# First version of the DLRM tower: on-chip one-hot lookup for the small tables, indirect gathers for the large ones, pair products and a three-layer MLP, hand-synchronised across five engines

A Trainium2 kernel in raw Bass, reviewed for correctness before it was run.

## The reference

~~~python
import numpy as np
import jax
import jax.numpy as jnp
def _softmax(x, axis=-1):
    return jax.nn.softmax(x, axis=axis)
def _gelu(x):
    return jax.nn.gelu(x, approximate=True)
def _silu(x):
    return jax.nn.silu(x)
def _sigmoid(x):
    return jax.nn.sigmoid(x)
def _layernorm(x, axis=-1, eps=1e-05):
    m = jnp.mean(x, axis=axis, keepdims=True)
    v = jnp.var(x, axis=axis, keepdims=True)
    return (x - m) / jnp.sqrt(v + eps)
def _scatter_add(tgt, idx, src, axis=0):
    return tgt.at[idx].add(src)
def _segment_sum(src, seg, n):
    return jax.ops.segment_sum(src, seg, n)
kernel_name = 'mk_dlrm_tower_d1_rec_r8_a3cba7'
def setup_inputs(seed: int=0):
    np.random.seed(seed)
    _w = jnp.asarray
    def _rec_inputs():
        import jax
        import jax.numpy as jnp
        _tk = jax.random.key(seed)
        dense_ctx = jax.random.normal(jax.random.fold_in(_tk, 190), (2048, 16), jnp.float32)
        ids = jnp.stack([jax.random.randint(jax.random.fold_in(_tk, 200 + f), (2048,), 0, v, jnp.int32) for f, v in enumerate([1000, 12500, 125000, 1250, 12500, 1250, 1250, 1000, 1000, 1250, 12500, 1250, 125000, 1000, 125000, 1000, 1250, 1250, 1000, 1000, 1000, 1250, 1250, 12500, 1000, 1250, 1000, 1000, 12500, 12500, 1000, 1250])], axis=1)
        tbl_0 = 0.05 * jax.random.normal(jax.random.fold_in(_tk, 500 + 0), (1000, 64), jnp.float32)
        tbl_1 = 0.05 * jax.random.normal(jax.random.fold_in(_tk, 500 + 1), (12500, 64), jnp.float32)
        tbl_2 = 0.05 * jax.random.normal(jax.random.fold_in(_tk, 500 + 2), (125000, 64), jnp.float32)
        tbl_3 = 0.05 * jax.random.normal(jax.random.fold_in(_tk, 500 + 3), (1250, 64), jnp.float32)
        tbl_4 = 0.05 * jax.random.normal(jax.random.fold_in(_tk, 500 + 4), (12500, 64), jnp.float32)
        tbl_5 = 0.05 * jax.random.normal(jax.random.fold_in(_tk, 500 + 5), (1250, 64), jnp.float32)
        tbl_6 = 0.05 * jax.random.normal(jax.random.fold_in(_tk, 500 + 6), (1250, 64), jnp.float32)
        tbl_7 = 0.05 * jax.random.normal(jax.random.fold_in(_tk, 500 + 7), (1000, 64), jnp.float32)
        tbl_8 = 0.05 * jax.random.normal(jax.random.fold_in(_tk, 500 + 8), (1000, 64), jnp.float32)
        tbl_9 = 0.05 * jax.random.normal(jax.random.fold_in(_tk, 500 + 9), (1250, 64), jnp.float32)
        tbl_10 = 0.05 * jax.random.normal(jax.random.fold_in(_tk, 500 + 10), (12500, 64), jnp.float32)
        tbl_11 = 0.05 * jax.random.normal(jax.random.fold_in(_tk, 500 + 11), (1250, 64), jnp.float32)
        tbl_12 = 0.05 * jax.random.normal(jax.random.fold_in(_tk, 500 + 12), (125000, 64), jnp.float32)
        tbl_13 = 0.05 * jax.random.normal(jax.random.fold_in(_tk, 500 + 13), (1000, 64), jnp.float32)
        tbl_14 = 0.05 * jax.random.normal(jax.random.fold_in(_tk, 500 + 14), (125000, 64), jnp.float32)
        tbl_15 = 0.05 * jax.random.normal(jax.random.fold_in(_tk, 500 + 15), (1000, 64), jnp.float32)
        tbl_16 = 0.05 * jax.random.normal(jax.random.fold_in(_tk, 500 + 16), (1250, 64), jnp.float32)
        tbl_17 = 0.05 * jax.random.normal(jax.random.fold_in(_tk, 500 + 17), (1250, 64), jnp.float32)
        tbl_18 = 0.05 * jax.random.normal(jax.random.fold_in(_tk, 500 + 18), (1000, 64), jnp.float32)
        tbl_19 = 0.05 * jax.random.normal(jax.random.fold_in(_tk, 500 + 19), (1000, 64), jnp.float32)
        tbl_20 = 0.05 * jax.random.normal(jax.random.fold_in(_tk, 500 + 20), (1000, 64), jnp.float32)
        tbl_21 = 0.05 * jax.random.normal(jax.random.fold_in(_tk, 500 + 21), (1250, 64), jnp.float32)
        tbl_22 = 0.05 * jax.random.normal(jax.random.fold_in(_tk, 500 + 22), (1250, 64), jnp.float32)
        tbl_23 = 0.05 * jax.random.normal(jax.random.fold_in(_tk, 500 + 23), (12500, 64), jnp.float32)
        tbl_24 = 0.05 * jax.random.normal(jax.random.fold_in(_tk, 500 + 24), (1000, 64), jnp.float32)
        tbl_25 = 0.05 * jax.random.normal(jax.random.fold_in(_tk, 500 + 25), (1250, 64), jnp.float32)
        tbl_26 = 0.05 * jax.random.normal(jax.random.fold_in(_tk, 500 + 26), (1000, 64), jnp.float32)
        tbl_27 = 0.05 * jax.random.normal(jax.random.fold_in(_tk, 500 + 27), (1000, 64), jnp.float32)
        tbl_28 = 0.05 * jax.random.normal(jax.random.fold_in(_tk, 500 + 28), (12500, 64), jnp.float32)
        tbl_29 = 0.05 * jax.random.normal(jax.random.fold_in(_tk, 500 + 29), (12500, 64), jnp.float32)
        tbl_30 = 0.05 * jax.random.normal(jax.random.fold_in(_tk, 500 + 30), (1000, 64), jnp.float32)
        tbl_31 = 0.05 * jax.random.normal(jax.random.fold_in(_tk, 500 + 31), (1250, 64), jnp.float32)
        _rk = jax.random.fold_in(_tk, 7)
        W_top1 = 0.0441942 * jax.random.normal(jax.random.fold_in(_tk, 801), (512, 512), jnp.float32)
        W_top2 = 0.0441942 * jax.random.normal(jax.random.fold_in(_tk, 802), (512, 256), jnp.float32)
        W_top3 = 0.0625 * jax.random.normal(jax.random.fold_in(_tk, 803), (256, 1), jnp.float32)
        b_top1 = jnp.zeros((512,), jnp.float32)
        b_top2 = jnp.zeros((256,), jnp.float32)
        return (dense_ctx, ids, tbl_0, tbl_1, tbl_2, tbl_3, tbl_4, tbl_5, tbl_6, tbl_7, tbl_8, tbl_9, tbl_10, tbl_11, tbl_12, tbl_13, tbl_14, tbl_15, tbl_16, tbl_17, tbl_18, tbl_19, tbl_20, tbl_21, tbl_22, tbl_23, tbl_24, tbl_25, tbl_26, tbl_27, tbl_28, tbl_29, tbl_30, tbl_31, W_top1, b_top1, W_top2, b_top2, W_top3)
    dense_ctx, ids, tbl_0, tbl_1, tbl_2, tbl_3, tbl_4, tbl_5, tbl_6, tbl_7, tbl_8, tbl_9, tbl_10, tbl_11, tbl_12, tbl_13, tbl_14, tbl_15, tbl_16, tbl_17, tbl_18, tbl_19, tbl_20, tbl_21, tbl_22, tbl_23, tbl_24, tbl_25, tbl_26, tbl_27, tbl_28, tbl_29, tbl_30, tbl_31, W_top1, b_top1, W_top2, b_top2, W_top3 = _rec_inputs()
    def _L0_rec_setup():
        import jax, jax.numpy as jnp
        import numpy as np
        NUM_FIELDS = 32
        BATCH = 2048
        EMBED_DIM = 64
        _pairs = np.array([(i, j) for i in range(NUM_FIELDS - 1) for j in range(i + 1, NUM_FIELDS)], dtype=np.int32)
        ROW = jnp.asarray(_pairs[:, 0])
        COL = jnp.asarray(_pairs[:, 1])
        key = jax.random.key(seed)
        x = jax.random.normal(key, (BATCH, NUM_FIELDS, EMBED_DIM), dtype=jnp.float32)
        return {'x': x}
    _L0_rec_all = _L0_rec_setup()
    _L0_rec_in = {k: v for k, v in _L0_rec_all.items() if k in ()}
    del _L0_rec_all
    return {'dense_ctx': dense_ctx, 'ids': ids, 'tbl_0': tbl_0, 'tbl_1': tbl_1, 'tbl_2': tbl_2, 'tbl_3': tbl_3, 'tbl_4': tbl_4, 'tbl_5': tbl_5, 'tbl_6': tbl_6, 'tbl_7': tbl_7, 'tbl_8': tbl_8, 'tbl_9': tbl_9, 'tbl_10': tbl_10, 'tbl_11': tbl_11, 'tbl_12': tbl_12, 'tbl_13': tbl_13, 'tbl_14': tbl_14, 'tbl_15': tbl_15, 'tbl_16': tbl_16, 'tbl_17': tbl_17, 'tbl_18': tbl_18, 'tbl_19': tbl_19, 'tbl_20': tbl_20, 'tbl_21': tbl_21, 'tbl_22': tbl_22, 'tbl_23': tbl_23, 'tbl_24': tbl_24, 'tbl_25': tbl_25, 'tbl_26': tbl_26, 'tbl_27': tbl_27, 'tbl_28': tbl_28, 'tbl_29': tbl_29, 'tbl_30': tbl_30, 'tbl_31': tbl_31, 'W_top1': W_top1, 'b_top1': b_top1, 'W_top2': W_top2, 'b_top2': b_top2, 'W_top3': W_top3}
def reference(dense_ctx, ids, tbl_0, tbl_1, tbl_2, tbl_3, tbl_4, tbl_5, tbl_6, tbl_7, tbl_8, tbl_9, tbl_10, tbl_11, tbl_12, tbl_13, tbl_14, tbl_15, tbl_16, tbl_17, tbl_18, tbl_19, tbl_20, tbl_21, tbl_22, tbl_23, tbl_24, tbl_25, tbl_26, tbl_27, tbl_28, tbl_29, tbl_30, tbl_31, W_top1, b_top1, W_top2, b_top2, W_top3):
    import jax
    import jax.numpy as jnp
    def _L0_rec_ref(x):
        import jax, jax.numpy as jnp
        import numpy as np
        NUM_FIELDS = 32
        BATCH = 2048
        EMBED_DIM = 64
        _pairs = np.array([(i, j) for i in range(NUM_FIELDS - 1) for j in range(i + 1, NUM_FIELDS)], dtype=np.int32)
        ROW = jnp.asarray(_pairs[:, 0])
        COL = jnp.asarray(_pairs[:, 1])
        s = jnp.sum(x, axis=-1)
        return s[:, ROW] * s[:, COL]
    e = jnp.stack([tbl_0[ids[:, 0]], tbl_1[ids[:, 1]], tbl_2[ids[:, 2]], tbl_3[ids[:, 3]], tbl_4[ids[:, 4]], tbl_5[ids[:, 5]], tbl_6[ids[:, 6]], tbl_7[ids[:, 7]], tbl_8[ids[:, 8]], tbl_9[ids[:, 9]], tbl_10[ids[:, 10]], tbl_11[ids[:, 11]], tbl_12[ids[:, 12]], tbl_13[ids[:, 13]], tbl_14[ids[:, 14]], tbl_15[ids[:, 15]], tbl_16[ids[:, 16]], tbl_17[ids[:, 17]], tbl_18[ids[:, 18]], tbl_19[ids[:, 19]], tbl_20[ids[:, 20]], tbl_21[ids[:, 21]], tbl_22[ids[:, 22]], tbl_23[ids[:, 23]], tbl_24[ids[:, 24]], tbl_25[ids[:, 25]], tbl_26[ids[:, 26]], tbl_27[ids[:, 27]], tbl_28[ids[:, 28]], tbl_29[ids[:, 29]], tbl_30[ids[:, 30]], tbl_31[ids[:, 31]]], axis=1)
    z = _L0_rec_ref(e)
    z = z.reshape(z.shape[0], -1)
    h = jnp.concatenate([z, dense_ctx], axis=1)
    h = jnp.maximum(h @ W_top1 + b_top1, 0.0)
    h = jnp.maximum(h @ W_top2 + b_top2, 0.0)
    y = h @ W_top3
    return y
_drawn_inputs = setup_inputs
def setup_inputs(seed=0):
    import zlib
    import numpy as np
    out = dict(_drawn_inputs(seed))
    spreads = {'b_top1': (0.0, 0.1), 'b_top2': (0.0, 0.1)}
    factors = {}
    for name, (base, spread) in spreads.items():
        noise = np.random.default_rng([zlib.crc32(name.encode()), seed]).standard_normal(out[name].shape)
        drawn = base * np.exp(spread * noise) if base else spread * noise
        out[name] = jnp.asarray(drawn.astype(out[name].dtype))
    for name, factor in factors.items():
        out[name] = (out[name] * factor).astype(out[name].dtype)
    return out
~~~

## The kernel

A first version; none has passed the check yet.

The kernel row-sums the 23 small tables in SBUF, splits each sum into three bf16 parts, and looks them up with one-hot matmuls packed eight to a PSUM bank, in four 32-column strips. The nine large tables are fetched by indirect DMA and summed after the gather. Selection matmuls lay out all field sums and form the left and right factors of the 496 pairs, and fp32 matmuls run the MLP. Batch tiles of 256 are double-buffered, and the lookup for tile t+1 is issued inside tile t.

~~~python
from contextlib import ExitStack
import concourse.bass as bass
import numpy as np
from concourse import mybir
P = 128
BATCH, FIELDS, DIM = 2048, 32, 64
VOCAB = [1000, 12500, 125000, 1250, 12500, 1250, 1250, 1000, 1000, 1250, 12500, 1250, 125000, 1000, 125000, 1000,
         1250, 1250, 1000, 1000, 1000, 1250, 1250, 12500, 1000, 1250, 1000, 1000, 12500, 12500, 1000, 1250]
GATHERED = [f for v in (125000, 12500) for f in range(FIELDS) if VOCAB[f] == v]
SMALL = [f for v in (1250, 1000) for f in range(FIELDS) if VOCAB[f] == v]
NG, NS = len(GATHERED), len(SMALL)
DENSE = 16
PAIRS = [(i, j) for i in range(FIELDS - 1) for j in range(i + 1, FIELDS)]
H1, H2 = 512, 256
CHUNKS = BATCH // P
TILE_CHUNKS = 2
TB = TILE_CHUNKS * P
TILES = BATCH // TB
TURNS = TILES // 2
ROWS_PER_PARTITION = 10
R = ROWS_PER_PARTITION
PARTS = 3
STRIPS = 4
STRIP = P // STRIPS
PACKS = (NS + STRIPS - 1) // STRIPS
SLOTS = STRIPS * PACKS
PAIRS_OF_PACKS = PACKS // 2
PLACE = {f: n for n, f in enumerate(GATHERED + SMALL)}
SUMROWS = PARTS * FIELDS
KT = H1 // P
NT2 = H2 // P
PAIR_ROWS_LAST = len(PAIRS) - (KT - 1) * P
GATHERS = NG * TILE_CHUNKS
GROUPS = 3
PER_GROUP = GATHERS // GROUPS
BROADCASTS = 1 + STRIPS
ROUND = 12582912.0
def table_pieces(vocab):
    partitions = vocab // R
    main = partitions // 16 * 16
    return [(0, main), (main, partitions - main)]
def constants():
    import ml_dtypes
    gather_rows = np.zeros((P, PACKS, SUMROWS))
    for s in range(NS):
        g, q = divmod(s, PACKS)
        for part in range(PARTS):
            for r in range(R):
                gather_rows[g * STRIP + part * R + r, q, part * FIELDS + NG + s] = 1
    pair = np.zeros((P, KT, 2, P))
    for n, ij in enumerate(PAIRS):
        for side in range(2):
            for part in range(PARTS):
                pair[part * FIELDS + PLACE[ij[side]], n // P, side, n % P] = 1
    ones = np.concatenate([gather_rows.reshape(P, -1), pair.reshape(P, -1), np.eye(P)], axis=1)
    counters = np.zeros((P, 2), np.float32)
    counters[:, 0] = np.arange(P)
    x = np.arange(P) % STRIP
    counters[:, 1] = np.where(x < PARTS * R, x % R, -1)
    return ones.astype(ml_dtypes.bfloat16), counters
def dlrm_tower(nc, ids_rows, ids_slots, dense_t, tables, W1, b1, W2, b2, W3, ones, counters, out):
    fp32, bf16, i32 = mybir.dt.float32, mybir.dt.bfloat16, mybir.dt.int32
    ALU, ACT, AX = mybir.AluOpType, mybir.ActivationFunctionType, mybir.AxisListType
    ctx = ExitStack()
    with ctx:
        def sb(name, shape, dt):
            return ctx.enter_context(nc.sbuf_tensor(name, shape, dt))
        def pb(name):
            return ctx.enter_context(nc.psum_tensor(name, [P, 512], fp32))
        def sem(name):
            return ctx.enter_context(nc.semaphore(name))
        ones_sb = sb("ones_sb", list(ones.shape), bf16)
        sel_rows = ones_sb[:, 0:PACKS * SUMROWS].rearrange("p (q m) -> p q m", q=PACKS)
        sel_pair = ones_sb[0:SUMROWS, PACKS * SUMROWS:PACKS * SUMROWS + KT * 2 * P].rearrange(
            "p (k s m) -> p k s m", k=KT, s=2)
        ident = ones_sb[:, PACKS * SUMROWS + KT * 2 * P:]
        count_sb = sb("count_sb", [P, 2], fp32)
        block_of_p, row_of_p = count_sb[:, 0:1], count_sb[:, 1:2]
        W1_sb = sb("W1_sb", [P, KT, H1], fp32)
        W2_sb = sb("W2_sb", [P, KT, H2], fp32)
        W3_sb = sb("W3_sb", [P, NT2], fp32)
        b1_sb = sb("b1_sb", [P, KT], fp32)
        b2_sb = sb("b2_sb", [P, NT2], fp32)
        rows = sb("rows", [P, NS, R * DIM], fp32)
        sums = sb("sums", [P, SLOTS, R], fp32)
        rest = sb("rest", [P, 2, SLOTS, R], fp32)
        sum_parts = sb("sum_parts", [P, SLOTS, STRIP], bf16)
        number = sb("number", [P, SLOTS * BATCH // P], i32)
        scaled = sb("scaled", [P, SLOTS * BATCH // P], fp32)
        block = sb("block", [P, SLOTS * BATCH // P], fp32)
        block_bf = sb("block_bf", [P, SLOTS * BATCH // P], bf16)
        row_bf = sb("row_bf", [P, SLOTS * BATCH // P], bf16)
        blocks_dram = nc.dram_tensor("blocks_dram", [TILES, SLOTS * TB], bf16).ap()
        row_dram = nc.dram_tensor("row_dram", [TILES, SLOTS * TB], bf16).ap()
        block_all = sb("block_all", [P, 2, SLOTS * TB], bf16)
        row_all = sb("row_all", [P, 2, PACKS, TB], bf16)
        onehot = sb("onehot", [P, 2, SLOTS, TB], bf16)
        picked = sb("picked", [P, 2, PACKS, TB], bf16)
        index = sb("index", [P, 2, TILE_CHUNKS, FIELDS], i32)
        gathered = sb("gathered", [P, 2, GATHERS, DIM], fp32)
        gsum = sb("gsum", [P, 2, NG, TILE_CHUNKS], fp32)
        grest = sb("grest", [P, 2, 2, NG, TILE_CHUNKS], fp32)
        gparts = sb("gparts", [P, 2, TILE_CHUNKS, PARTS, FIELDS], bf16)
        sums_t = sb("sums_t", [SUMROWS, 2, TB], bf16)
        right = sb("right", [P, 2, 2, TB], fp32)
        z = sb("z", [P, 2, KT, TB], fp32)
        h1 = sb("h1", [P, KT, TB], fp32)
        h2 = sb("h2", [P, NT2, TB], fp32)
        y_all = sb("y_all", [P, CHUNKS], fp32)
        ps_look = [pb("ps_look0"), pb("ps_look1")]
        ps_s = pb("ps_s")
        ps_left, ps_right = pb("ps_left"), pb("ps_right")
        ps_h1 = [pb("ps_h1a"), pb("ps_h1b")]
        ps_h2 = pb("ps_h2")
        ps_sum = ps_s[0:SUMROWS, 0:TB]
        ps_l, ps_r = [ps_left, ps_h1[0]], [ps_right, ps_h1[1]]
        ps_second = [ps_h2[:, 0:TB], ps_h1[0][:, 0:TB]]
        ps_y = ps_h1[1][:, 0:TILE_CHUNKS]
        ids_in = sem("ids_in")
        const_in = sem("const_in")
        count_in = sem("count_in")
        weights_in = sem("weights_in")
        bias_in = sem("bias_in")
        table_in = [sem(f"table_in{q}") for q in range(PACKS)]
        blocks_found = sem("blocks_found")
        blocks_stored = sem("blocks_stored")
        broadcast_in = [sem(f"broadcast_in{b}") for b in range(2)]
        index_in = [sem(f"index_in{b}") for b in range(2)]
        dense_in = [sem(f"dense_in{b}") for b in range(2)]
        gather_in = [[sem(f"gather_in{b}{g}") for g in range(GROUPS)] for b in range(2)]
        dve_step = sem("dve_step")
        tables_split = sem("tables_split")
        onehot_built = sem("onehot_built")
        looked_up = sem("looked_up")
        row_picked = sem("row_picked")
        gather_summed = sem("gather_summed")
        gather_split = sem("gather_split")
        sums_in_psum = sem("sums_in_psum")
        sums_copied = sem("sums_copied")
        pairs_in_psum = sem("pairs_in_psum")
        right_copied = sem("right_copied")
        z_ready = sem("z_ready")
        h1_in_psum = sem("h1_in_psum")
        h1_ready = sem("h1_ready")
        h2_in_psum = sem("h2_in_psum")
        h2_ready = sem("h2_ready")
        y_in_psum = sem("y_in_psum")
        y_copied = sem("y_copied")
        out_written = sem("out_written")
        def load_tables(eng, pieces):
            for s, first, n in pieces:
                eng.dma_start(rows[first:first + n, s, :],
                              tables[SMALL[s]][first * R:(first + n) * R, :].rearrange("(p r) d -> p (r d)", r=R)
                              ).then_inc(table_in[s % PACKS], 16)
        def pieces_of_pack(q):
            return [(g * PACKS + q, *piece) for g in range(STRIPS) if g * PACKS + q < NS
                    for piece in table_pieces(VOCAB[SMALL[g * PACKS + q]])]
        table_pieces_in_order = [x for q in range(PACKS) for x in pieces_of_pack(q)]
        bl = ctx.enter_context(nc.Block())
        @bl.sync
        def _(sp):
            def load_tile(t, b):
                sp.dma_start(block_all[:, b, :],
                             blocks_dram[bass.ds(t, 1), :].broadcast_to([P, SLOTS * TB])
                             ).then_inc(broadcast_in[b], 16)
            def load_rows(t, b):
                for g in range(STRIPS):
                    sp.dma_start(row_all[g * STRIP:(g + 1) * STRIP, b, :, :].rearrange("p q n -> p (q n)"),
                                 row_dram[bass.ds(t, 1), g * PACKS * TB:(g + 1) * PACKS * TB]
                                 .broadcast_to([STRIP, PACKS * TB])).then_inc(broadcast_in[b], 16)
            def load_index(t, b):
                sp.dma_start(index[:, b, :, :], ids_rows[:, bass.ds(t * TILE_CHUNKS, TILE_CHUNKS), :]
                             ).then_inc(index_in[b], 16)
            def load_dense(t, b):
                sp.dma_start(z[PAIR_ROWS_LAST:P, b, KT - 1, :], dense_t[:, bass.ds(t * TB, TB)]
                             ).then_inc(dense_in[b], 16)
            sp.dma_start(number[:, :], ids_slots).then_inc(ids_in, 16)
            for t in range(2):
                load_index(t, t)
            sp.dma_start(count_sb[:, :], counters).then_inc(count_in, 16)
            load_tables(sp, table_pieces_in_order[0:14:2])
            sp.wait_ge(blocks_found, 2)
            sp.dma_start(blocks_dram.rearrange("t n -> (t n)").rearrange("(p x) -> p x", p=P), block_bf[:, :]
                         ).then_inc(blocks_stored, 16)
            sp.dma_start(row_dram.rearrange("t n -> (t n)").rearrange("(p x) -> p x", p=P), row_bf[:, :]
                         ).then_inc(blocks_stored, 16)
            load_tables(sp, table_pieces_in_order[14:20:2])
            sp.wait_ge(blocks_stored, 32)
            for t in range(2):
                load_tile(t, t)
                load_rows(t, t)
            load_tables(sp, table_pieces_in_order[20::2])
            for t in range(2):
                load_dense(t, t)
            with sp.Fori(0, TURNS - 1) as turn:
                for b in range(2):
                    t = turn * 2 + b
                    sp.wait_ge(onehot_built, t + 1)
                    load_tile(t + 2, b)
                    sp.wait_ge(row_picked, t * PAIRS_OF_PACKS + PAIRS_OF_PACKS)
                    load_rows(t + 2, b)
                    sp.wait_ge(gather_summed, t * GROUPS + GROUPS)
                    load_index(t + 2, b)
                    sp.wait_ge(h1_in_psum, t * 2 + 2)
                    load_dense(t + 2, b)
            sp.wait_ge(y_copied, TILES)
            sp.dma_start(out, y_all[:, :]).then_inc(out_written, 16)
            sp.wait_ge(out_written, 16)
        @bl.gpsimd
        def _(pool):
            for t in range(TILES):
                b = t % 2
                pool.wait_ge(index_in[b], 16 * (t // 2 + 1))
                for n in range(GATHERS):
                    f, c = divmod(n, TILE_CHUNKS)
                    if t >= 2 and n % PER_GROUP == 0:
                        pool.wait_ge(gather_summed, (t - 2) * GROUPS + n // PER_GROUP + 1)
                    pool.indirect_dma_start(
                        gathered[:, b, n, :], None, tables[GATHERED[f]],
                        bass.IndirectOffsetOnAxis(index[:, b, c, GATHERED[f]:GATHERED[f] + 1], 0)
                    ).then_inc(gather_in[b][n // PER_GROUP], 16)
        @bl.scalar
        def _(act):
            act.dma_start(ones_sb[:, :], ones).then_inc(const_in, 16)
            load_tables(act, table_pieces_in_order[1::2])
            act.dma_start(b1_sb[:, :], b1).then_inc(bias_in, 16)
            act.dma_start(b2_sb[:, :], b2).then_inc(bias_in, 16)
            act.dma_start(W1_sb[:, :, :], W1.rearrange("(k p) n -> p k n", p=P)).then_inc(weights_in, 16)
            act.dma_start(W2_sb[:, :, :], W2.rearrange("(k p) n -> p k n", p=P)).then_inc(weights_in, 16)
            act.dma_start(W3_sb[:, :], W3).then_inc(weights_in, 16)
            act.wait_ge(bias_in, 32)
            def tile(t, b):
                act.wait_ge(sums_in_psum, t + 1)
                act.activation(sums_t[:, b, :], ps_sum, ACT.Copy).then_inc(sums_copied, 1)
                for half in range(2):
                    act.wait_ge(pairs_in_psum, t * 2 + half + 1)
                    act.activation(right[:, half, :, :].rearrange("p k n -> p (k n)"), ps_r[half][:, :], ACT.Copy
                                   ).then_inc(right_copied, 1)
                for k in range(KT):
                    if k % 2 == 0:
                        act.wait_ge(h1_in_psum, t * 2 + k // 2 + 1)
                    act.activation(h1[:, k, :], ps_h1[k // 2][:, k % 2 * TB:(k % 2 + 1) * TB], ACT.Relu,
                                   bias=b1_sb[:, k:k + 1]).then_inc(h1_ready, 1)
                for k in range(NT2):
                    act.wait_ge(h2_in_psum, t * NT2 + k + 1)
                    act.activation(h2[:, k, :], ps_second[k], ACT.Relu,
                                   bias=b2_sb[:, k:k + 1]).then_inc(h2_ready, 1)
                act.wait_ge(y_in_psum, t + 1)
                act.activation(y_all[:, bass.ds(t * TILE_CHUNKS, TILE_CHUNKS)], ps_y, ACT.Copy
                               ).then_inc(y_copied, 1)
            with act.Fori(0, TURNS) as turn:
                for b in range(2):
                    tile(turn * 2 + b, b)
        @bl.vector
        def _(dve):
            steps = [0]
            def step(instruction, base=0):
                steps[0] += 1
                instruction.then_inc(dve_step, 1)
                dve.wait_ge(dve_step, base + steps[0])
            def split(parts, value, left, base=0):
                step(dve.tensor_copy(parts[0], value), base)
                step(dve.tensor_tensor(left[0], value, parts[0], ALU.subtract), base)
                step(dve.tensor_copy(parts[1], left[0]), base)
                step(dve.tensor_tensor(left[1], left[0], parts[1], ALU.subtract), base)
                return dve.tensor_copy(parts[2], left[1])
            def build_onehot(t, b, arrivals):
                dve.wait_ge(broadcast_in[b], arrivals)
                dve.tensor_scalar(onehot[:, b, :, :].rearrange("p s n -> p (s n)"), block_all[:, b, :],
                                  block_of_p, None, ALU.is_equal).then_inc(onehot_built, 1)
            def pick_rows(t, b):
                for i in range(PAIRS_OF_PACKS):
                    dve.wait_ge(looked_up, t * PAIRS_OF_PACKS + i + 1)
                    dve.scalar_tensor_tensor(
                        picked[:, b, 2 * i:2 * i + 2, :].rearrange("p q n -> p (q n)"),
                        row_all[:, b, 2 * i:2 * i + 2, :].rearrange("p q n -> p (q n)"),
                        row_of_p, ps_look[i % 2][:, :], ALU.is_equal, ALU.mult).then_inc(row_picked, 1)
            def tile(t, b, base):
                for g in range(GROUPS):
                    dve.wait_ge(gather_in[b][g], (t + 2 - b) * 8 * PER_GROUP)
                    n = slice(g * PER_GROUP, (g + 1) * PER_GROUP)
                    last = dve.tensor_reduce(gsum[:, b, :, :].rearrange("p f c -> p (f c)")[:, n],
                                             gathered[:, b, n, :], AX.X, ALU.add).then_inc(gather_summed, 1)
                dve.wait_ge(gather_summed, t * GROUPS + GROUPS)
                split([gparts[:, b, :, k, 0:NG].rearrange("p c f -> p f c") for k in range(PARTS)],
                      gsum[:, b, :, :], [grest[:, b, k, :, :] for k in range(2)], base).then_inc(gather_split, 1)
                for half in range(2):
                    dve.wait_ge(right_copied, t * 2 + half + 1)
                    if half == 0:
                        dve.tensor_tensor(z[:, b, 0:2, :].rearrange("p k n -> p (k n)"), ps_l[0][:, :],
                                          right[:, 0, :, :].rearrange("p k n -> p (k n)"), ALU.mult
                                          ).then_inc(z_ready, 1)
                    else:
                        dve.tensor_tensor(z[:, b, 2, :], ps_l[1][:, 0:TB], right[:, 1, 0, :], ALU.mult
                                          ).then_inc(z_ready, 1)
                        dve.tensor_tensor(z[0:PAIR_ROWS_LAST, b, 3, :], ps_l[1][0:PAIR_ROWS_LAST, TB:2 * TB],
                                          right[0:PAIR_ROWS_LAST, 1, 1, :], ALU.mult).then_inc(z_ready, 1)
            dve.wait_ge(ids_in, 16)
            step(dve.tensor_scalar(scaled[:, :], number[:, :], 1.0 / R, -0.45, ALU.mult, ALU.add))
            step(dve.tensor_scalar(block[:, :], scaled[:, :], ROUND, -ROUND, ALU.add, ALU.add))
            dve.tensor_copy(block_bf[:, :], block[:, :]).then_inc(blocks_found, 1)
            dve.scalar_tensor_tensor(row_bf[:, :], block[:, :], -float(R), number[:, :], ALU.mult, ALU.add
                                     ).then_inc(blocks_found, 1)
            dve.memset(sums[:, :, :], 0.0).then_inc(dve_step, 1)
            dve.memset(sum_parts[:, :, :], 0.0).then_inc(dve_step, 1)
            dve.memset(gparts[:, :, :, :, :], 0.0).then_inc(dve_step, 1)
            steps[0] += 3
            dve.wait_ge(dve_step, steps[0])
            dve.wait_ge(count_in, 16)
            for i in range(PAIRS_OF_PACKS):
                for q in (2 * i, 2 * i + 1):
                    dve.wait_ge(table_in[q], 16 * len(pieces_of_pack(q)))
                    for s in range(q, NS, PACKS):
                        n = VOCAB[SMALL[s]] // R
                        dve.tensor_reduce(sums[0:n, s, :], rows[0:n, s, :].rearrange("p (r d) -> p r d", d=DIM),
                                          AX.X, ALU.add).then_inc(dve_step, 1)
                        steps[0] += 1
                dve.wait_ge(dve_step, steps[0])
                def of_pair(x):
                    return x.rearrange("p (g q) r -> p g q r", g=STRIPS)[:, :, 2 * i:2 * i + 2, :]
                split([of_pair(sum_parts[:, :, k * R:(k + 1) * R]) for k in range(PARTS)],
                      of_pair(sums[:, :, :]), [of_pair(rest[:, k, :, :]) for k in range(2)]).then_inc(tables_split, 1)
                if i == 0:
                    build_onehot(0, 0, 16 * BROADCASTS)
            pick_rows(0, 0)
            before = steps[0]
            per_tile = 4
            with dve.Fori(0, TURNS - 1) as turn:
                for b in range(2):
                    t = turn * 2 + b
                    steps[0] = before
                    build_onehot(t + 1, 1 - b, (turn + 1 + b) * 16 * BROADCASTS)
                    tile(t, b, t * per_tile)
                    pick_rows(t + 1, 1 - b)
            for b in range(2):
                t = TILES - 2 + b
                steps[0] = before
                if b == 0:
                    build_onehot(t + 1, 1, TURNS * 16 * BROADCASTS)
                tile(t, b, t * per_tile)
                if b == 0:
                    pick_rows(t + 1, 1)
        @bl.tensor
        def _(pe):
            def look_up(t, b, i):
                for q in (2 * i, 2 * i + 1):
                    for g in range(STRIPS):
                        s = g * PACKS + q
                        last = pe.matmul(ps_look[i % 2][g * STRIP:(g + 1) * STRIP, q % 2 * TB:(q % 2 + 1) * TB],
                                         sum_parts[:, s, :], onehot[:, b, s, :], start=True, stop=True,
                                         tile_position=(0, g * STRIP))
                last.then_inc(looked_up, 1)
            def look_up_start(t, b):
                pe.wait_ge(onehot_built, t + 1)
                for i in range(PAIRS_OF_PACKS - 1):
                    look_up(t, b, i)
            def look_up_end(t, b):
                pe.wait_ge(row_picked, t * PAIRS_OF_PACKS + 1)
                look_up(t, b, PAIRS_OF_PACKS - 1)
            def tile(t, b, more):
                pe.wait_ge(row_picked, t * PAIRS_OF_PACKS + PAIRS_OF_PACKS)
                for q in range(PACKS):
                    pe.matmul(ps_sum, sel_rows[:, q, :], picked[:, b, q, :], start=(q == 0), stop=False)
                pe.wait_ge(gather_split, t + 1)
                for c in range(TILE_CHUNKS):
                    last = pe.matmul(ps_sum[:, c * P:(c + 1) * P],
                                     gparts[:, b, c, :, :].rearrange("p k f -> p (k f)"), ident,
                                     start=False, stop=(c == TILE_CHUNKS - 1))
                last.then_inc(sums_in_psum, 1)
                pe.wait_ge(sums_copied, t + 1)
                for half in range(2):
                    if half == 1:
                        pe.wait_ge(y_copied, t)
                    for k in range(2):
                        for side, ps in enumerate((ps_l[half], ps_r[half])):
                            last = pe.matmul(ps[:, k * TB:(k + 1) * TB], sel_pair[:, 2 * half + k, side, :],
                                             sums_t[:, b, :], start=True, stop=True)
                    last.then_inc(pairs_in_psum, 1)
                if more:
                    look_up_start(t + 1, 1 - b)
                pe.wait_ge(dense_in[b], (t + 2 - b) * 8)
                pe.wait_ge(z_ready, t * 3 + 3)
                for n in range(KT):
                    for k in range(KT):
                        last = pe.matmul(ps_h1[n // 2][:, n % 2 * TB:(n % 2 + 1) * TB],
                                         W1_sb[:, k, n * P:(n + 1) * P], z[:, b, k, :],
                                         start=(k == 0), stop=(k == KT - 1))
                    if n % 2:
                        last.then_inc(h1_in_psum, 1)
                if more:
                    look_up_end(t + 1, 1 - b)
                for n in range(NT2):
                    for k in range(KT):
                        if n == 0:
                            pe.wait_ge(h1_ready, t * KT + k + 1)
                        last = pe.matmul(ps_second[n], W2_sb[:, k, n * P:(n + 1) * P], h1[:, k, :],
                                         start=(k == 0), stop=(k == KT - 1))
                    last.then_inc(h2_in_psum, 1)
                pe.wait_ge(h2_ready, t * NT2 + NT2)
                for c in range(TILE_CHUNKS):
                    for k in range(NT2):
                        last = pe.matmul(ps_y[:, c:c + 1], h2[:, k, c * P:(c + 1) * P], W3_sb[:, k:k + 1],
                                         start=(k == 0), stop=(k == NT2 - 1))
                last.then_inc(y_in_psum, 1)
            pe.wait_ge(const_in, 16)
            pe.wait_ge(onehot_built, 1)
            for i in range(PAIRS_OF_PACKS):
                pe.wait_ge(tables_split, i + 1)
                if i == PAIRS_OF_PACKS - 1:
                    pe.wait_ge(row_picked, 1)
                look_up(0, 0, i)
            pe.wait_ge(weights_in, 48)
            with pe.Fori(0, TURNS - 1) as turn:
                for b in range(2):
                    tile(turn * 2 + b, b, True)
            for b in range(2):
                tile(TILES - 2 + b, b, b == 0)
def kernel(**inputs):
    import concourse.bacc as _bacc
    from concourse.bass_utils import run_bass_kernel_spmd as _run
    nc = _bacc.Bacc("TRN2", target_bir_lowering=False, num_devices=1)
    a = {k: np.ascontiguousarray(v) for k, v in inputs.items()}
    ids = a["ids"].reshape(P, CHUNKS, FIELDS)
    by_slot = ids[:, :, SMALL + [SMALL[-1]] * (SLOTS - NS)].reshape(P, TILES, TILE_CHUNKS, SLOTS)
    ones, counters = constants()
    arrays = {
        "ids_rows": ids,
        "ids_slots": by_slot.transpose(1, 3, 2, 0).reshape(P, SLOTS * BATCH // P),
        "dense_t": a["dense_ctx"].reshape(P, CHUNKS, DENSE).transpose(2, 1, 0).reshape(DENSE, BATCH),
        "W1": a["W_top1"], "b1": a["b_top1"].reshape(KT, P).T,
        "W2": a["W_top2"], "b2": a["b_top2"].reshape(NT2, P).T,
        "W3": a["W_top3"].reshape(NT2, P).T, "ones": ones, "counters": counters,
    }
    for f in range(FIELDS):
        arrays[f"tbl_{f}"] = a[f"tbl_{f}"]
    arrays = {k: np.ascontiguousarray(v) for k, v in arrays.items()}
    ap = {k: nc.dram_tensor(f"in_{k}", v.shape, mybir.dt.from_np(v.dtype), kind="ExternalInput").ap()
          for k, v in arrays.items()}
    out = nc.dram_tensor("out_y", (P, CHUNKS), mybir.dt.float32, kind="ExternalOutput").ap()
    dlrm_tower(nc, ap["ids_rows"], ap["ids_slots"], ap["dense_t"], [ap[f"tbl_{f}"] for f in range(FIELDS)],
               ap["W1"], ap["b1"], ap["W2"], ap["b2"], ap["W3"], ap["ones"], ap["counters"], out)
    r = _run(nc, [{f"in_{k}": v for k, v in arrays.items()}], core_ids=[0])
    return r.results[0]["out_y"].reshape(BATCH, 1)
~~~

## The check

The check is the build for the chip, then a run in the instruction-level simulator with its race detector on. The run must end, and the outputs must be finite and agree with the reference within bounds. The ways it can end:

A. it passes
B. a data race: two accesses to the same memory (SBUF, PSUM or DRAM) that nothing orders, a PSUM bank conflict among them
C. a semaphore race: a wait that different increments can meet, or an increment or clear that is not ordered with a wait and can change what the wait sees
D. deadlock or hang: instructions wait on each other for ever, whether the build finds the cycle, the simulator stops, or the run times out
E. NaN or inf turns up in an output or on the way
F. wrong values: finite, but they differ from the reference by more than the check allows
G. a read of memory that was never written or still holds another tile's data, or an access out of bounds
H. the build refuses the kernel: no space, an operand or instruction that the hardware rules do not allow, or a check of the builder such as low-precision accumulation
I. the chip stops the program with an error

## The review, before the run

**PSUM banks.** All eight banks are in use, and `ps_h1` carries four roles per tile: second-half pairs, layer 1, the second half of layer 2, and y.
- The second-half pairs follow `pe.wait_ge(y_copied, t)`. That is ScalarE's last read of both banks in tile t-1.
- Layer 1 follows `pe.wait_ge(z_ready, t * 3 + 3)`. VectorE has then read `ps_l[1]`, and ScalarE read `ps_r[1]` before that.
- `ps_second[1]` is written after four `h1_ready` waits, so all ReLU reads are over. `ps_y` is written after `h2_ready` reaches 2t+2.
- While layer 1 fills `ps_h1[1]`, ScalarE reads only `ps_h1[0]`.
- `ps_left` and `ps_right` are rewritten after the previous tile's `z_ready`, and `ps_s` after `sums_copied`.
- `ps_look[0]` is used by i=0 and i=2. `look_up_end` waits for `row_picked` at 3(t+1)+1, and tile t starts only after 3t+3 picks.

**Written bits.** A second `start=True` in a bank clears bits but not finished data, as the Trainium skill's PSUM page says. `ps_sum` opens over all 256 columns at q=0, so both transposing matmuls accumulate. Only the second one carries `stop`, and the page says that flag has no effect.

**Semaphore counts.**
- `broadcast_in[b]` gains 16·5 = 80 per tile. `(turn + 1 + b) * 16 * BROADCASTS` gives 80(turn+1) for the odd tile and 80(turn+2) for the next even tile. The tail waits for 320.
- `gather_in` gains 96 per group and tile, and `(t + 2 - b) * 8 * PER_GROUP` is 96(turn+1).
- `table_in` gets eight pieces for packs 0–4 and six for pack 5. SyncE and ScalarE together issue all 46.
- `dve_step` stands at 5+23+12 = 40 before the loop and gains four per tile, which matches `per_tile`.
- SyncE loads tiles 2–7, VectorE builds one-hots 1–6 and then 7, and ScalarE runs four turns.

**SBUF reuse.**
- `block_all` waits on `onehot_built`, `row_all` on the three picks, `index` on the three sums, and the dense rows of `z` on `h1_in_psum`.
- `gathered` is refilled group by group after `gather_summed`.
- `onehot[b]`, `picked[b]`, `gparts[b]` and `sums_t[b]` are protected transitively: VectorE's `looked_up` and `right_copied` waits, and ScalarE's `sums_in_psum` wait, follow TensorE's last read.
- The reads of `gsum`, `sums` and `block` by the engine that wrote them each follow a semaphore wait.
- The DRAM round trip is fenced by `sp.wait_ge(blocks_stored, 32)`.

**Deadlock.** TensorE in tile t needs one-hot t+1, which VectorE builds before `tile(t)`. The loads for it come from SyncE's iteration t-1, which waits only on layer 1 of tile t-1. In set-up, lookup 2 waits for pick 0, which needs only lookup 0. No cycle found.

**Initialisation and bounds.** `sums`, `sum_parts` and `gparts` are zeroed first, so rows past 100 or 125, the dummy slot 23 and rows 30–31 of each strip hold zeros. All four strips of `ps_look` are written. `z` is covered by rows 0–111 from VectorE and 112–127 from DMA. SBUF comes to about 173 KiB per partition.

**Layout and numerics.** Columns run chunk-major then partition in ids, dense and identity alike, so y lands at p·16+c. `scaled` lies within 0.45 of the block number, so the 1.5·2^23 trick rounds to it. Blocks up to 124 and rows up to 9 are exact in bf16. Three bf16 parts recover nearly all of fp32, each selection picks one exact part, and the MLP is fp32.

**Hardware rules.** No VectorE instruction takes two PSUM inputs. Compute operands start at partition 0, except strip outputs at 0/32/64/96, which match `tile_position`. The table-split subtract uses three free dimensions, which a tensor-tensor layout holds.

**Least trusted.** The four-role `ps_h1` banks, then builder acceptance of the mixed int32/fp32 `scalar_tensor_tensor` and the strip matmuls.

A 0.71, B 0.06, C 0.03, D 0.03, E 0.01, F 0.05, G 0.03, H 0.07, I 0.01

Forecast: A

## The result

The version passed the check.

## Why

The result gives only the verdict. No earlier try and no run with a part left out is shown, so the reasons below come from reading the code, and each slip named is not run.

**Banks with four roles.** `ps_h1` holds second-half pairs, layer 1, the second half of layer 2, and y.
- `pe.wait_ge(y_copied, t)` stands before the half-1 pair matmuls, so ScalarE has finished with both banks in tile t-1.
- `pe.wait_ge(z_ready, t * 3 + 3)` stands before layer 1. All three products are then done, and VectorE could start them only after `right_copied`, so ScalarE's copy is done too.
- Layer 2 waits for four `h1_ready` increments before `ps_second[1]` reuses `ps_h1[0]`. y waits for `h2_ready` at 2t+2.
- The `y_copied` wait is not the lone guard. TensorE has already passed `pe.wait_ge(sums_copied, t + 1)`, and ScalarE's copy of `ps_sum` in tile t follows its copy of `ps_y` in tile t-1 in that engine's own order. The `y_copied` wait states the hand-over directly.

**Look-up banks.** `ps_look[0]` serves i=0 and i=2. `pe.wait_ge(row_picked, t * PAIRS_OF_PACKS + 1)` holds the third look-up until VectorE has read the first. A tile starts only after three picks per tile so far, which frees both banks for the next `look_up_start`.

**Accumulation.** `start=(q == 0)` opens `ps_sum` over all 256 columns, and the later packs and both `gparts` matmuls add to it. The memset of `gparts` makes the columns from `NG` on zero, so the `gparts` matmuls add nothing to the small fields. With `start=True` on the first `gparts` matmul, the packs' results would be lost: its own columns are overwritten, and the cleared bits make the second chunk overwrite as well.

**DMA counts.** Each tile adds 5·16 = 80 to `broadcast_in[b]`. VectorE waits for the full 80 per use. SyncE sends the next five only after `onehot_built` has shown that VectorE passed that wait, so increments of two tiles cannot mix. `gather_in` works the same way at 6·16 = 96 per group, with the refill behind `gather_summed`. `blocks_stored` is awaited at 32, the full sum of two DMAs. A wait for 16 there could be met by parts of both stores.

**VectorE's own chain.** `step` raises `dve_step` and waits for it. Set-up leaves the count at 2 + 3 + 23 + 12 = 40. Each tile adds four, and `base` is `t * per_tile` with `per_tile = 4`. A base that was too small would let later trips pass their waits early.

**No cycle.** In set-up, TensorE's third look-up waits for pick 0. That pick needs only look-up 0, plus the three table splits that stand before it on VectorE. In the loop, VectorE builds the one-hot for t+1 before `tile(t)`, from loads that SyncE sent after tile t-1's one-hot and picks (for t=0, in set-up).

**Numbers.** `scaled` is id/10 - 0.45, so it lies within 0.45 of the block number and adding `ROUND` rounds it to that block. Blocks up to 124 and rows up to 9 are exact in bf16. Each `ps_sum` entry holds one bf16 part, so the ScalarE copy into the bf16 `sums_t` loses nothing. One matmul with `sel_pair` then adds the three parts, and its output in PSUM is fp32. Storing an undivided sum in `sums_t` would round it to bf16.

**Unwritten memory.** The memsets of `sums` and `sum_parts` cover the partitions past 100 or 125, the dummy slot 23 and rows 30–31 of each strip.

The evidence does not settle the margin of the comparison, nor which waits could be dropped.

## On a chip

The pass leaves open whether the strip matmuls and bank hand-overs run clean on silicon, where the Trainium skill's PSUM page says two engines in one bank and quadrant at the same time raise an error instead of stalling; by the code's waits this should not happen. Nothing shown covers speed or the accuracy of the fp32 matmuls on a chip.

## The review in hindsight

The forecast was right. The deciding step was to take the four uses of `ps_h1` in program order and name the wait before each, then to check that each shared DMA semaphore is awaited at its full sum before the next batch is sent.

Two sentences are loose, neither enough to move the verdict. "each selection picks one exact part" is true of `sel_rows`, but `sel_pair` sets three ones in the column of each pair and side, so its matmul adds three parts. What keeps accuracy is that each part is still exact when it reaches `sums_t`, which the review does not spell out.

"which waits only on layer 1 of tile t-1" is also inexact. That SyncE trip waits on `onehot_built`, `row_picked`, `gather_summed` and `h1_in_psum`. The broadcasts needed for one-hot t+1 stand before the last two. The conclusion that there is no cycle holds.

The operands listed as least trusted, the mixed int32/fp32 `scalar_tensor_tensor` and the strip matmuls, were accepted by the build.

## What to carry to other kernels

When a PSUM bank has several roles per trip, write the roles in program order and name, for each change, the wait that shows the last reader is done. When several DMAs share a semaphore, wait for the full sum and check that the next batch cannot be sent before that wait has passed, because the Trainium skill's DMA page says partial counts do not tell which data has landed. When a value is split into bf16 parts, follow each part to the place where they are added and check that nothing narrower than fp32 holds the sum.
